# A change to a kernel

A Trainium2 kernel in raw Bass. Each change is traced through the code before it is run; then its result is given, and at the end why.

## The kernel

This version passes the check below. Parts that the changes do not touch are left out, as marked.

~~~python
from contextlib import ExitStack
import concourse.bass as bass
from concourse import mybir
F32 = mybir.dt.float32
F32R = mybir.dt.float32r
BF16 = mybir.dt.bfloat16
ALU = mybir.AluOpType
ACT = mybir.ActivationFunctionType
ds = bass.ds
P = 128
LN_EPS = 1e-5
RMS_EPS = 1e-6
TILES = 4
GT = TILES * P
def pack_columns(widths):
    at, out = 0, {}
    for name, w in widths:
        out[name] = (at, at + w)
        at += w
    return out, at
def setup_columns(batch, poles, length):
    return pack_columns([("cT", batch), ("residues", poles), ("log_poles", poles), ("d_skip", 1),
                         ("short_w", 9), ("short_b", 3), ("pre_w", 1), ("post_w", 1), ("gate", 2),
                         ("ident", P), ("time", length)])
def weight_columns(hidden):
    return pack_columns([("out", P), ("up_b", 3 * hidden // P)])
def split_columns(ff, hidden):
    return pack_columns([("l1", ff), ("l2", ff), ("up", 3 * hidden), ("gate", P)])
def adaln_block(nc, x, setup, wmod, win, weights, downs, raw, l3w, rows, out, batch, length, poles, ff, hidden):
    TOK = batch * length
    NG = TOK // GT
    NT = TOK // P
    SEQ = GT // length
    FFC = 3
    FW = ff // FFC
    HC = hidden // P
    UP = 3 * hidden // P
    CG = 8
    NCG = P // CG
    PARTS = 3
    REG = PARTS * CG * NT
    HW = 3 * P
    SLOTS = 5
    EARLY = SLOTS - 1
    HALF = CG // 2
    LAST = NCG - 1
# ... lines 47 to 51 left out
    MOD = 7
    RING = 4
    with ExitStack() as ctx:
        def sb(name, shape, dt=F32):
            return ctx.enter_context(nc.sbuf_tensor(name, shape, dt))
        def sem(name):
            return ctx.enter_context(nc.semaphore(name))
        bank = [ctx.enter_context(nc.psum_tensor(f"bank{i}", [P, 512], F32)) for i in range(8)]
        filt_dram = nc.dram_tensor("filter_parts", [P, PARTS * HW], BF16)
        mod_dram = nc.dram_tensor("modulation", [batch, 5 * P], F32)
# ... lines 62 to 80 left out
        with ExitStack() as early:
            def sb1(name, width, dt=F32):
                return early.enter_context(nc.sbuf_tensor(name, [P, width], dt))
            toep_early = sb1("toep_early", EARLY * 2 * half_w, BF16)
            with ExitStack() as phase1_only:
                def sb0(name, width, dt=F32):
                    return phase1_only.enter_context(nc.sbuf_tensor(name, [P, width], dt))
# ... lines 88 to 105 left out
        def C(name):
            return cst[:, sc[name][0]:sc[name][1]]
        def W(name):
            return w_sb[:, wc[name][0]:wc[name][1]]
        ident = C("ident")
        P1_LAG = 4
        wmod_at = TOK - raw_w - 6 * P
        filt_at = wmod_at - 3 * length - PARTS * HW // 2
        filt, filt_r, time = (x2T[:, filt_at + i * length:filt_at + (i + 1) * length] for i in range(3))
        filt_p = x2T[:, wmod_at - PARTS * HW // 2:wmod_at].bitcast(BF16)
        assert filt_at >= GT
        decay = [y_all[:, i * length:(i + 1) * length] for i in range(poles)]
        mod_at = poles * length
        mod_sb = y_all[0:batch, mod_at:mod_at + MOD * P]
        bias2 = y_all[0:batch, mod_at + MOD * P:mod_at + (MOD + 3) * P]
        sign = y_all[0:batch, mod_at + (MOD + 3) * P:mod_at + (MOD + 5) * P]
        taps_row = y_all[:, mod_at + (MOD + 5) * P:mod_at + (MOD + 11) * P]
        win_sb = y_all[:, mod_at + (MOD + 11) * P:mod_at + (MOD + 14) * P]
        raw_sb = x2T[:, TOK - raw_w:TOK]
        wmod_sb = x2T[:, TOK - raw_w - 6 * P:TOK - raw_w]
        names = """down_in setup_in time_in wmod_in win_in raw_in w_in x_in0 x_in1 x_in2 rows_in mod_out filt_out silu mod_mm mod_a mod_b mod_c mod_ready
        half_set decay_done filt_acc filt_zero filt_sum filt_d filt_1 filt_2 filt_3 filt_ready win_scaled w_hi_s w_lo_s gate_set
        mod1_in bn1 mvar1 veps1 rstd1_s cent_s h_s sumsq1_s meps1 rms1_s hnorm_s trh hT_s z_s zx2_s acc_s x2_s tap1 conv_s
        xvT_s trx xv1_s rest_s xv2_s rest_free
        conv_mm y_act y_dve
        yc_s trY yx_s up_mm up_act up_dve outp y2_s sumsq2 meps2 rms2 znorm_s trZ zT_hi zT_lo l3_mm xu_g xu_s ag_s xn_s
        gT_mm gT_s wd_hi wd_lo lo_dve lo_pool down_s ffoT_s trO g_now_s
        bn2 mvar2 veps2 rstd2_s cent2_s h2_s trH h2T_hi h2T_lo router x1_s x0_s fin
        xin_in mod3_in stored""".split()
        S = {n: sem(n) for n in names}
        toep_in = [sem(f"toep_in{i}") for i in range(2 * SLOTS)]
        passed = {str(e.engine): sem(f"passed{i}") for i, e in enumerate((nc.scalar, nc.vector, nc.gpsimd))}
        def toeplitz_half(i):
            t, at = (toep_early, i) if i < 2 * EARLY else (toep_late, i - 2 * EARLY)
            return t[:, at * half_w:(at + 1) * half_w]
        block = ctx.enter_context(nc.Block())
# ... lines 142 to 145 left out
        def hold(engine, name, value):
            engine.wait_ge(S[name], value)
            engine.sem_inc(passed[str(engine.engine)], 1)
        def tok(s, j):
            return res[:, ds(s * GT + j * P, P)]
        def group(s):
            return res[:, ds(s * GT, GT)]
        def by_channel(ap):
            return ap.rearrange("p (j g c) -> p g c j", j=TILES, c=CG)
        def packed(ap):
            return ap.rearrange("p (g c j) -> p g c j", j=TILES, c=CG)
        def xv_part(n, s):
            v = xv[:, :].rearrange("p (g q) -> p g q", q=REG)[:, :, n * CG * NT:(n + 1) * CG * NT]
            return v.rearrange("p g (c t) -> p g c t", t=NT)[:, :, :, ds(s * TILES, TILES)]
        def y_group(s):
            v = y_all.rearrange("p (g q) -> p g q", q=REG // 2)[:, :, 0:CG * NT]
            return v.rearrange("p g (c t) -> p g c t", t=NT)[:, :, :, ds(s * TILES, TILES)]
        def mod_rows(first, count, s):
            v = mod_dram.ap()[ds(s * SEQ, SEQ), first * P:(first + count) * P]
            return bass.AP(tensor=v.tensor, offset=v.offset, ap=[[0, P]] + [list(d) for d in v.ap])
        def mod_tile(t, row, rows, b):
            at = (b * rows + row) * P
            return t[:, at:at + P]
        def per_sequence(t, row, rows):
            v = t[:, :].rearrange("p (b r c) -> p b r c", b=SEQ, r=rows)[:, :, row:row + 1, :]
            return v.to_broadcast([P, SEQ, TILES // SEQ, P])
        def tiles(ap):
            return ap.rearrange("p (b q c) -> p b q c", b=SEQ, c=P)
        def phase1(engine, step, setup_part=None):
            for s in range(P1_LAG):
                step(s, s % 2)
                if setup_part:
                    setup_part(s)
            with engine.Fori(P1_LAG // 2, NG // 2) as h:
                step(h * 2, 0, True)
                step(h * 2 + 1, 1, True)
            for s in range(NG, NG + P1_LAG):
                step(s, s % 2)
        def split_by_dve(g):
            return isinstance(g, int) and g >= NG - 2
        def split_rest(engine, g):
            engine.wait_ge(S["rest_s"], g + 2)
            engine.tensor_copy(xv_part(1, g), packed(rest[:, :])).then_inc(S["xv2_s"], 1)
            engine.wait_ge(S["xv2_s"], g + 1)
            engine.tensor_tensor(xv_part(2, g), packed(rest[:, :]), xv_part(1, g), ALU.subtract).then_inc(S["rest_free"], 1)
        def z_bank(n, odd_step, lag):
            return bank[(1, 5)[(odd_step + lag) % 2] + n]
        def has(s, g_lag, loop):
            return loop or 0 <= s - g_lag < NG
        def phase3(engine, step):
            step(0, True, False)
            step(1, True, True)
            with engine.Fori(2, NG) as s:
                step(s, True, True, done=True)
            step(NG, False, True, done=True)
        CB = bank[3:8]
        Y_ACT, Y_DVE = (SLOTS + 1) // 2, SLOTS // 2
        def all_y(engine):
            engine.wait_ge(S["y_act"], NCG // SLOTS * Y_ACT + 2)
            engine.wait_ge(S["y_dve"], NCG // SLOTS * Y_DVE + 1)
        def copy_y(engine, s):
            engine.tensor_copy(by_channel(yc[:, :]), y_group(s)).then_inc(S["yc_s"], 1)
        BEFORE = 7
        MLP = 2 * FFC
        KS = UP + MLP
        UB = bank[4:8]
        L3B = (bank[0], bank[2])
        SQT = TILES // SEQ
        DVE_FULL = (1, 2, 3, 4, 5)
        LO_POOL = (9,)
        def ffn_place(k):
            return k if k < BEFORE else k + MLP
        FFN_PLACES = [ffn_place(k) for k in range(UP)]
        MLP_PLACES = [BEFORE + j for j in range(MLP)]
        ALL = sorted(FFN_PLACES + MLP_PLACES)
        BY_ACT = set(FFN_PLACES + MLP_PLACES[0::2])
        BY_DVE = set([ffn_place(k) for k in DVE_FULL] + MLP_PLACES[1::2])
        def places(s):
            if isinstance(s, int) and s == 0:
                return MLP_PLACES
            return FFN_PLACES if isinstance(s, int) and s == NG else ALL
        def count(kind, s, q):
            here = sum(1 for i in places(s) if i in kind and i <= q)
            if isinstance(s, int) and s == 0:
                return here
            return sum(1 for i in MLP_PLACES if i in kind) + (s - 1) * len(kind) + here
        def filled(s, q):
            return count(set(ALL), s, q)
        def same_bank_before(s, q):
            here = [i for i in places(s) if i < q and i % 4 == q % 4]
            if here:
                return s, here[-1]
            if isinstance(s, int) and s == 0:
                return None
            return s - 1, [i for i in places(s - 1) if i % 4 == q % 4][-1]
        def slot_used(s, k):
            return (s - 1) * UP + k - RING + 1
        LO_DVE = [k for k in range(UP) if k not in LO_POOL]
        def ring(t, k):
            return t[:, (k % RING) * GT:(k % RING + 1) * GT]
        def low_of_hidden(engine, s, k):
            engine.wait_ge(S["up_act"], count(BY_ACT, s, ffn_place(k)))
            engine.tensor_tensor(ring(hid_lo, k), ring(hid, k), ring(hid_hi, k).bitcast(F32),
                                 ALU.subtract).then_inc(S["lo_pool" if k in LO_POOL else "lo_dve"], 1)
        @block.sync
        def _(sp):
            def row_copies(dst, first, count, partitions):
                src = bass.AP(tensor=rows.tensor, offset=first * P, ap=[[0, partitions], [1, count * P]])
                sp.dma_start(dst, src).then_inc(S["rows_in"], 16)
            sp.dma_start(cst[:, :], setup[:, 0:setup_w - length]).then_inc(S["setup_in"], 16)
            sp.dma_start(wmod_sb, wmod).then_inc(S["wmod_in"], 16)
            sp.dma_start(time, setup[:, setup_w - length:]).then_inc(S["time_in"], 16)
            row_copies(bias2, 0, 3, batch)
            row_copies(taps_row, 3, 6, P)
            sp.dma_start(win_sb, win).then_inc(S["win_in"], 16)
            sp.dma_start(res3[:, 0:P1_LAG * TILES, :], x_tok[:, 0:P1_LAG * TILES, :]).then_inc(S["x_in0"], 16)
            sp.dma_start(raw_sb, raw).then_inc(S["raw_in"], 16)
            sp.wait_ge(S["mod_ready"], 1)
            sp.dma_start(mod_dram.ap(), mod_sb[:, 0:5 * P]).then_inc(S["mod_out"], 16)
            sp.wait_ge(S["mod_out"], 16)
            sp.dma_start(mod1[:, :], mod_rows(0, 2, 0)).then_inc(S["mod1_in"], 16)
            def load_x(first, end, done):
                tiles_of = slice(first * TILES, end * TILES)
                sp.dma_start(res3[:, tiles_of, :], x_tok[:, tiles_of, :]).then_inc(S[done], 16)
            def load_mod1(s):
                sp.wait_ge(S["h_s"], s)
                sp.dma_start(mod1[:, :], mod_rows(0, 2, s)).then_inc(S["mod1_in"], 16)
            load_x(P1_LAG, 2 * P1_LAG, "x_in1")
            load_mod1(1)
            load_x(2 * P1_LAG, NG, "x_in2")
            load_mod1(2)
            sp.dma_start(w_sb[:, :], weights).then_inc(S["w_in"], 16)
            sp.dma_start(l3_sb[:, :], l3w).then_inc(S["w_in"], 16)
            sp.wait_ge(S["filt_ready"], 1)
            sp.dma_start(filt_dram.ap(), filt_p).then_inc(S["filt_out"], 16)
            load_mod1(3)
            sp.wait_ge(S["filt_out"], 16)
            def load_toeplitz(cg, slot, half):
                src = filt_dram.ap()[ds(cg * CG + half * HALF, HALF), 0:1]
                rows = bass.AP(tensor=src.tensor, offset=src.offset, ap=[[1, P], [HW, HALF * PARTS], [1, 2 * P]])
                dst = toeplitz_half(2 * slot + half).rearrange("p (r k) -> p r k", k=2 * P)
                sp.dma_start(dst, rows).then_inc(toep_in[2 * slot + half], 16)
# ... lines 288 to 297 left out
            def refill(r, slot):
                for h in range(2):
                    sp.wait_ge(S["conv_mm"], ((r - 1) * SLOTS + slot) * 2 + h + 1)
                    load_toeplitz(r * SLOTS + slot, slot, h)
# ... lines 302 to 305 left out
            sp.wait_ge(S["conv_mm"], 2 * LAST)
            sp.dma_start(down_raw, downs).then_inc(S["down_in"], 16)
            sp.dma_start(xin3, x_tok[:, 0:TILES, :]).then_inc(S["xin_in"], 16)
            sp.dma_start(mod3[:, :], mod_rows(2, 3, 0)).then_inc(S["mod3_in"], 16)
            def load(s):
                sp.wait_ge(S["xn_s"], SEQ * (s + 1))
                sp.dma_start(xin3, x_tok[:, ds((s + 1) * TILES, TILES), :]).then_inc(S["xin_in"], 16)
                sp.wait_ge(S["h2_s"], s + 1)
                sp.dma_start(mod3[:, :], mod_rows(2, 3, s + 1)).then_inc(S["mod3_in"], 16)
            def store(g):
                sp.wait_ge(S["fin"], g + 1)
                sp.dma_start(out_tok[:, ds(g * TILES, TILES), :], res3[:, ds(g * TILES, TILES), :]).then_inc(S["stored"], 16)
# ... lines 318 to 326 left out
        def _(act):
            act.wait_ge(S["setup_in"], 16)
            act.activation(silu_c[:, :], C("cT"), ACT.Silu).then_inc(S["silu"], 1)
            act.wait_ge(S["time_in"], 16)
            for n in range(poles):
                lp = C("log_poles")[:, n:n + 1]
                act.activation(decay[n], time, ACT.Exp, scale=lp).then_inc(S["decay_done"], 1)
            act.wait_ge(S["raw_in"], 16)
            l12, ups = slice(0, 2 * ff), slice(2 * ff, raw_w)
            act.activation(w_hi[:, l12], raw_sb[:, l12], ACT.Copy, scale=C("post_w"))
# ... lines 337 to 339 left out
            def step(s, odd, loop=False):
                if has(s, 2, loop):
                    hold(act, "rms1_s", s - 1)
                    if has(s, 3, loop):
                        hold(act, "trh", s - 2)
                    for j in range(TILES):
                        i = act.activation(hnorm[:, j * P:(j + 1) * P], tok(s - 2, j), ACT.Copy, scale=rms[:, j:j + 1])
                    i.then_inc(S["hnorm_s"], 1)
                if has(s, 2, loop):
                    act.wait_ge(S["trh"], s - 1)
                    act.activation(hT[odd][:, :], bank[0][:, :], ACT.Copy).then_inc(S["hT_s"], 1)
                if has(s, 1, loop):
                    hold(act, "h_s", s)
                    for j in range(TILES):
                        i = act.activation(bank[7][:, j * P:(j + 1) * P], tok(s - 1, j), ACT.Square, accum_out=sumsq[:, j:j + 1])
                    i.then_inc(S["sumsq1_s"], 1)
                if has(s, 3, loop):
                    for n, (k, dst, scale) in enumerate(((1, acc1, C("short_w")[:, 5:6]), (2, accv, 1.0))):
                        hold(act, "z_s", (s - 3) * 2 + n + 1)
                        if has(s, 4, loop):
                            hold(act, "xvT_s", s - 3)
                        act.activation(dst[:, :], z_bank(n, odd, 3)[:, :], ACT.Identity, scale=scale,
                                       bias=C("short_b")[:, k:k + 1]).then_inc(S["acc_s"], 1)
                if has(s, 3, loop):
                    hold(act, "zx2_s", s - 2)
                    act.activation(x2T[:, ds((s - 3) * GT, GT)], bank[3][:, :], ACT.Identity,
                                   bias=C("short_b")[:, 0:1]).then_inc(S["x2_s"], 1)
                if has(s, 4, loop):
                    hold(act, "trx", s - 3)
                    act.activation(xv_part(0, s - 4), by_channel(bank[4][:, :]), ACT.Copy).then_inc(S["xv1_s"], 1)
            def setup_part(s):
                if s == P1_LAG - 1:
                    act.wait_ge(S["mod_out"], 16)
                    act.wait_ge(S["filt_out"], 16)
                    act.wait_ge(S["win_scaled"], 1)
                    act.wait_ge(S["w_lo_s"], 1)
            phase1(act, step, setup_part)
            def put(cg, b):
                hold(act, "conv_mm", 2 * (cg + 1))
                act.activation(y_all[:, ds(cg * (REG // 2), CG * NT)], CB[b][:, :], ACT.Copy).then_inc(S["y_act"], 1)
            act.activation(gelu_warm[:, :], gate_diff[:, :], ACT.Gelu_apprx_tanh)
            act.sem_inc(S["y_act"], 1)
            with act.Fori(0, NCG // SLOTS) as r:
                for b in range(0, SLOTS, 2):
                    put(r * SLOTS + b, b)
            put(LAST, 0)
            act.wait_ge(S["w_in"], 32)
            act.wait_ge(S["down_in"], 16)
            act.activation(w_down[0][:, :], down_raw, ACT.Copy).then_inc(S["wd_hi"], 1)
            def relu(s, k):
                q = ffn_place(k)
                bias = W("up_b")[:, k:k + 1]
                if k in DVE_FULL:
                    act.wait_ge(S["up_dve"], count(BY_DVE, s, q))
                    act.activation(ring(hid_hi, k), ring(hid, k), ACT.Copy).then_inc(S["up_act"], 1)
                    return
                act.wait_ge(S["up_mm"], filled(s, q))
                if not (isinstance(s, int) and slot_used(s, k) <= 0):
                    act.wait_ge(S["down_s"], slot_used(s, k))
                act.activation(ring(hid, k), UB[q % 4][:, :], ACT.Relu, bias=bias)
                act.activation(ring(hid_hi, k), UB[q % 4][:, :], ACT.Relu, bias=bias).then_inc(S["up_act"], 1)
# ... lines 401 to 439 left out
                    for b in range(SEQ):
                        of_b = slice(b * length, (b + 1) * length)
                        i = act.activation(ffoT[:, of_b], bank[3][:, of_b], ACT.Identity, scale=g_now[:, 2 * b + 1:2 * b + 2],
                                           bias=g_now[:, 2 * b:2 * b + 1])
                    i.then_inc(S["ffoT_s"], 1)
            phase3(act, step3)
        @block.vector
        def _(dve):
            dve.wait_ge(S["setup_in"], 16)
            dve.tensor_tensor(gate_diff[:, :], C("gate")[:, 1:2], C("gate")[:, 0:1], ALU.subtract).then_inc(S["gate_set"], 1)
            dve.wait_ge(S["mod_mm"], 1)
            m = bank[5][0:batch, :]
            m2 = bank[6][0:batch, 0:2 * P]
            def row(n, count=1):
                return mod_sb[:, n * P:(n + count) * P]
            dve.wait_ge(S["rows_in"], 32)
            dve.tensor_scalar(row(0), m[:, P:2 * P], 1.0, None, ALU.add)
            dve.tensor_copy(row(1), m[:, 0:P])
            dve.tensor_scalar(row(3), m2[:, 0:P], 1.0, None, ALU.add)
            dve.tensor_copy(row(4), m[:, 3 * P:4 * P])
            dve.tensor_scalar(sign[:, 0:P], m[:, 2 * P:3 * P], 0.0, 2.0, ALU.is_ge, ALU.mult)
            dve.tensor_scalar(sign[:, P:2 * P], m2[:, P:2 * P], 0.0, 2.0, ALU.is_ge, ALU.mult)
            dve.tensor_copy(row(2), m[:, 2 * P:3 * P])
            dve.tensor_copy(row(6), m2[:, P:2 * P])
            dve.tensor_tensor(bias2[:, 0:P], bias2[:, 0:P], bias2[:, P:2 * P], ALU.add).then_inc(S["mod_a"], 1)
            dve.wait_ge(S["mod_a"], 1)
            dve.tensor_tensor(bias2[:, 0:P], bias2[:, 0:P], bias2[:, 2 * P:3 * P], ALU.add)
            dve.tensor_scalar(sign, sign, -1.0, None, ALU.add)
            for n in (2, 6):
                i = dve.scalar_tensor_tensor(row(n), row(n), -1.0, row(n), ALU.mult, ALU.max)
            i.then_inc(S["mod_b"], 1)
            dve.wait_ge(S["mod_b"], 1)
            for n, at_s in ((2, 0), (6, P)):
                i = dve.scalar_tensor_tensor(row(n), row(n), 0.25, sign[:, at_s:at_s + P], ALU.max, ALU.mult)
            i.then_inc(S["mod_c"], 1)
            dve.wait_ge(S["mod_c"], 1)
            dve.tensor_tensor(row(5), row(6), bias2[:, 0:P], ALU.mult).then_inc(S["mod_ready"], 1)
            acc = (filt, filt_r)
            for n in range(poles):
                dve.wait_ge(S["decay_done"], n + 1)
                r = C("residues")[:, n:n + 1]
                if n < 2:
                    dve.tensor_scalar(acc[n], decay[n], r, None, ALU.mult).then_inc(S["filt_acc"], 1)
                else:
                    dve.wait_ge(S["filt_acc"], n - 1)
                    dve.scalar_tensor_tensor(acc[n % 2], decay[n], r, acc[n % 2], ALU.mult, ALU.add).then_inc(S["filt_acc"], 1)
            dve.wait_ge(S["filt_acc"], poles)
            dve.tensor_tensor(filt, filt, filt_r, ALU.add).then_inc(S["filt_sum"], 1)
            dve.wait_ge(S["filt_sum"], 1)
            dve.tensor_tensor(filt[:, 0:1], filt[:, 0:1], C("d_skip"), ALU.add).then_inc(S["filt_d"], 1)
            def scale_win():
                dve.wait_ge(S["win_in"], 16)
                dve.wait_ge(S["rows_in"], 32)
                dve.tensor_scalar(win_x1[:, :], win_sb[:, P:2 * P], C("pre_w"), None, ALU.mult)
                for k in range(3):
                    for n, at_w in enumerate((0, 2 * P)):
                        at = (3 * n + k) * P
                        i = dve.scalar_tensor_tensor(win_taps[:, at:at + P], win_sb[:, at_w:at_w + P], C("pre_w"), taps_row[:, at:at + P],
                                                     ALU.mult, ALU.mult)
                i.then_inc(S["win_scaled"], 1)
                dve.wait_ge(S["gT_mm"], 1)
                for k in range(2):
                    i = dve.tensor_copy(gT[:, :].rearrange("p (b k) -> p k b", k=2)[:, k, :], bank[4][:, k * batch:(k + 1) * batch])
                i.then_inc(S["gT_s"], 1)
            def split_filter():
                taps = [filt_p[:, n * HW + P - 1:n * HW + P - 1 + length] for n in range(PARTS)]
                dve.wait_ge(S["filt_zero"], 1)
                dve.wait_ge(S["filt_d"], 1)
                dve.tensor_copy(taps[0], filt).then_inc(S["filt_1"], 1)
                dve.wait_ge(S["filt_1"], 1)
                dve.tensor_tensor(filt_r, filt, taps[0], ALU.subtract).then_inc(S["filt_2"], 1)
                dve.wait_ge(S["filt_2"], 1)
                dve.tensor_copy(taps[1], filt_r).then_inc(S["filt_3"], 1)
                dve.wait_ge(S["filt_3"], 1)
                dve.tensor_tensor(taps[2], filt_r, taps[1], ALU.subtract).then_inc(S["filt_ready"], 1)
            high = w_hi[:, :].bitcast(F32)
            def split_weights():
                dve.wait_ge(S["w_hi_s"], 1)
                dve.scalar_tensor_tensor(w_lo[:, 0:2 * ff], raw_sb[:, 0:2 * ff], C("post_w"), high[:, 0:2 * ff], ALU.mult, ALU.subtract)
                dve.scalar_tensor_tensor(w_lo[:, raw_w:], high[:, raw_w:], -1.0, gate_diff[:, :].to_broadcast([P, P]), ALU.mult, ALU.add)
                dve.tensor_tensor(w_lo[:, 2 * ff:raw_w], raw_sb[:, 2 * ff:], high[:, 2 * ff:raw_w], ALU.subtract).then_inc(S["w_lo_s"], 1)
            def normalise(s, dst, cent, rows, scale_row, shift_row, tag, rstd_tag, meanwhile=None):
                for j in range(TILES):
                    i = dve.scalar_tensor_tensor(cent(j), tok(s, j), mv[:, 2 * j:2 * j + 1],
                                                 mod_tile(rows, scale_row[0], scale_row[1], j * P // length),
                                                 ALU.subtract, ALU.mult)
                i.then_inc(S[tag], 1)
                if meanwhile:
                    meanwhile()
                dve.wait_ge(S[tag], s + 1)
                dve.wait_ge(S[rstd_tag], s + 1)
                for j in range(TILES):
                    i = dve.scalar_tensor_tensor(dst(j), cent(j), rstd[:, j:j + 1],
                                                 mod_tile(rows, shift_row[0], shift_row[1], j * P // length),
                                                 ALU.mult, ALU.add)
                return i
            def statistics(s, bn, mvar):
                for j in range(TILES):
                    i = dve.bn_stats(stats[:, 6 * j:6 * j + 6], tok(s, j))
                i.then_inc(S[bn], 1)
                aggregate(s, bn, mvar)
            def aggregate(s, bn, mvar):
                hold(dve, bn, s + 1)
                for j in range(TILES):
                    i = dve.bn_aggr(mv[:, 2 * j:2 * j + 2], stats[:, 6 * j:6 * j + 6])
                i.then_inc(S[mvar], 1)
                dve.wait_ge(S[mvar], s + 1)
            def step(s, odd, loop=False):
                if has(s, 0, loop):
                    dve.wait_ge(S["x_in0"], 16)
                    if loop:
                        dve.wait_ge(S["x_in1"], 16)
                        dve.wait_ge(S["x_in2"], 16)
                    statistics(s, "bn1", "mvar1")
                if has(s, 3, loop):
                    def tap(lag):
                        v = acc1[:, :].rearrange("p (b t) -> p b t", t=length)[:, :, lag:length]
                        z = z_bank(0, odd, 3)[:, :].rearrange("p (b t) -> p b t", t=length)[:, :, 0:length - lag]
                        return dve.scalar_tensor_tensor(v, z, C("short_w")[:, 5 - lag:6 - lag], v, ALU.mult, ALU.add)
                    dve.wait_ge(S["acc_s"], (s - 3) * 2 + 1)
                    tap(1).then_inc(S["tap1"], 1)
                    dve.wait_ge(S["tap1"], s - 2)
                    tap(2).then_inc(S["conv_s"], 1)
                if has(s, 4, loop):
                    dve.wait_ge(S["xv1_s"], s - 3)
                    dve.wait_ge(S["rest_free"], s - 3)
                    dve.tensor_tensor(packed(rest[:, :]), by_channel(bank[4][:, :]), xv_part(0, s - 4),
                                      ALU.subtract).then_inc(S["rest_s"], 1)
                    if split_by_dve(s - 4):
                        split_rest(dve, s - 4)
                if has(s, 0, loop):
                    dve.wait_ge(S["mod1_in"], (s + 1) * 16)
                    normalise(s, lambda j: tok(s, j), lambda j: tok(s, j), mod1, (0, 2), (1, 2), "cent_s", "rstd1_s").then_inc(S["h_s"], 1)
            dve.sem_inc(S["rest_s"], 1)
            def setup_part(s):
                if s < 3:
                    (scale_win, split_filter, split_weights)[s]()
            phase1(dve, step, setup_part)
            def put(cg, b):
                dve.wait_ge(S["conv_mm"], 2 * (cg + 1))
                dve.tensor_copy(y_all[:, ds(cg * (REG // 2), CG * NT)], CB[b][:, :]).then_inc(S["y_dve"], 1)
            dve.sem_inc(S["y_dve"], 1)
            with dve.Fori(0, NCG // SLOTS) as r:
                for b in range(1, SLOTS, 2):
                    put(r * SLOTS + b, b)
            all_y(dve)
            copy_y(dve, 0)
            def relu(s, k):
                q = ffn_place(k)
                dve.wait_ge(S["up_mm"], filled(s, q))
                if not (isinstance(s, int) and slot_used(s, k) <= 0):
                    dve.wait_ge(S["down_s"], slot_used(s, k))
                dve.tensor_scalar(ring(hid, k), UB[q % 4][:, :], W("up_b")[:, k:k + 1], 0.0, ALU.add, ALU.max).then_inc(S["up_dve"], 1)
            def low_part(parts, src, done):
                dve.tensor_tensor(parts[1][:, :], src, parts[0][:, :].bitcast(F32), ALU.subtract).then_inc(S[done], 1)
            def finish(g):
                dve.wait_ge(S["trO"], g + 1)
                dve.tensor_tensor(group(g), group(g), bank[0][:, :], ALU.add).then_inc(S["fin"], 1)
            def step3(s, mixer, ffn, done=False):
                if mixer:
                    dve.wait_ge(S["trY"], s + 1)
                    dve.tensor_tensor(yx[:, :], bank[0][:, :], x2T[:, ds(s * GT, GT)], ALU.mult).then_inc(S["yx_s"], 1)
                if ffn:
                    dve.wait_ge(S["router"], s)
                    for h in range(2):
                        i = dve.scalar_tensor_tensor(h2T1[h][:, :], bank[1][:, :], 0.0, h2T[h][:, :].bitcast(F32), ALU.is_gt, ALU.mult)
                    i.then_inc(S["x1_s"], 1)
                if mixer:
                    dve.wait_ge(S["outp"], s + 1)
                    dve.tensor_tensor(y2[:, :], bank[2][:, :], group(s), ALU.add).then_inc(S["y2_s"], 1)
                if isinstance(s, int) and s == 0:
                    dve.wait_ge(S["wd_hi"], 1)
# ... lines 612 to 627 left out
                if mixer:
                    for n in range(FFC):
# ... lines 630 to 632 left out
                        m = mlp[:, n * GT:(n + 1) * GT]
                        dve.tensor_tensor(m, UB[q % 4][0:FW, :], m, ALU.mult).then_inc(S["up_dve"], 1)
                if ffn:
                    low_of_hidden(dve, s, 7)
                if mixer:
                    dve.wait_ge(S["xu_s"], s + 1)
                    def add_mlp(b):
                        dve.wait_ge(S["ag_s"], SEQ * s + b + 1)
                        dve.tensor_tensor(res[:, ds(s * GT + b * length, length)], y2[:, b * length:(b + 1) * length],
                                          xin[:, b * length:(b + 1) * length], ALU.add).then_inc(S["xn_s"], 1)
                    for b in range(SEQ):
                        dve.wait_ge(S["l3_mm"], SEQ * s + b + 1)
                        dve.tensor_tensor(tiles(y2[:, :])[:, b], tiles(L3B[b][:, :])[:, b], per_sequence(mod3, 0, 3)[:, b],
                                          ALU.mult).then_inc(S["ag_s"], 1)
                        add_mlp(b)
                        hold(dve, "xn_s", SEQ * s + b + 1)
# ... lines 649 to 652 left out
                    normalise(s, lambda j: hn2[:, j * P:(j + 1) * P], lambda j: cent2[:, j * P:(j + 1) * P], mod3, (1, 3), (2, 3),
                              "cent2_s", "rstd2_s", (lambda: low_of_hidden(dve, s, 8)) if ffn else None).then_inc(S["h2_s"], 1)
                elif ffn:
                    low_of_hidden(dve, s, 8)
                if ffn:
                    for k in (10, 11):
                        low_of_hidden(dve, s, k)
                if mixer:
                    dve.wait_ge(S["h2T_hi"], s + 1)
                    low_part(h2T, bank[1][:, :], "h2T_lo")
            phase3(dve, step3)
            finish(NG - 1)
        @block.gpsimd
        def _(pool):
            pool.sem_inc(S["rest_free"], 1)
            pool.memset(filt_p, 0.0).then_inc(S["filt_zero"], 1)
            pool.memset(half[:, :], -0.5).then_inc(S["half_set"], 1)
            pool.wait_ge(S["half_set"], 1)
            pool.wait_ge(S["mod_out"], 16)
            def inverse_root(dst, src, mul, eps, mid, done, n):
                pool.tensor_scalar(dst, src, mul, eps, ALU.mult, ALU.add).then_inc(S[mid], 1)
                pool.wait_ge(S[mid], n)
                pool.tensor_tensor(dst, dst, half[:, :], ALU.pow).then_inc(S[done], 1)
            var = mv[:, :].rearrange("p (j k) -> p j k", k=2)[:, :, 1]
            def rms_scale(s, loop):
                hold(pool, "sumsq1_s", s)
                if has(s, 2, loop):
                    hold(pool, "hnorm_s", s - 1)
                inverse_root(rms[:, :], sumsq[:, :], 1.0 / P, RMS_EPS, "meps1", "rms1_s", s)
            def step(s, odd, loop=False):
                if isinstance(s, int) and 0 < s < P1_LAG:
                    rms_scale(s, loop)
                if has(s, 0, loop):
                    hold(pool, "mvar1", s + 1)
                    if has(s, 1, loop):
                        hold(pool, "h_s", s)
                    inverse_root(rstd[:, :], var, 1.0, LN_EPS, "veps1", "rstd1_s", s + 1)
                if has(s, 1, loop) and not (isinstance(s, int) and s < P1_LAG):
                    rms_scale(s, loop)
                if has(s, 3, loop):
                    pool.wait_ge(S["conv_s"], s - 2)
                    pool.wait_ge(S["acc_s"], (s - 2) * 2)
                    if has(s, 4, loop):
                        pool.wait_ge(S["trx"], s - 3)
                    a, v, dst = (t[:, :].rearrange("p (j t) -> p j t", t=P) for t in (acc1, accv, xvT))
                    pool.tensor_tensor(dst[:, :, ::-1], a, v, ALU.mult).then_inc(S["xvT_s"], 1)
                if has(s, 4, loop) and not split_by_dve(s - 4):
                    split_rest(pool, s - 4)
            phase1(pool, step)
            def step3(s, mixer, ffn, done=False, last=False):
# ... lines 703 to 713 left out
                if mixer:
                    pool.wait_ge(S["mod3_in"], (s + 1) * 16)
                    pool.wait_ge(S["xin_in"], (s + 1) * 16)
                    pool.tensor_tensor(tiles(cent2[:, :]), tiles(y2[:, :]), per_sequence(mod3, 0, 3), ALU.mult).then_inc(S["xu_g"], 1)
                    pool.wait_ge(S["xu_g"], s + 1)
                    pool.tensor_tensor(xin[:, :], xin[:, :], cent2[:, :], ALU.add).then_inc(S["xu_s"], 1)
                    if not last:
                        if isinstance(s, int) and s == 0:
                            all_y(pool)
                        pool.wait_ge(S["trY"], s + 1)
# ... lines 724 to 730 left out
            step3(1, True, True)
            with pool.Fori(2, NG - 1) as s:
                step3(s, True, True, done=True)
            step3(NG - 1, True, True, done=True, last=True)
            step3(NG, False, True, done=True)
        @block.tensor
        def _(pe):
            pe.wait_ge(S["silu"], 1)
            pe.wait_ge(S["wmod_in"], 16)
            pe.matmul(bank[5][0:batch, :], silu_c[:, :], wmod_sb[:, 0:512], start=True, stop=True)
            pe.matmul(bank[6][0:batch, 0:256], silu_c[:, :], wmod_sb[:, 512:768], start=True, stop=True).then_inc(S["mod_mm"], 1)
            pe.wait_ge(S["mod_ready"], 1)
            for k, row in enumerate((5, 6)):
                i = pe.transpose(bank[4][:, k * batch:(k + 1) * batch], mod_sb[:, row * P:(row + 1) * P], ident[0:batch, 0:batch])
            i.then_inc(S["gT_mm"], 1)
            pe.wait_ge(S["win_scaled"], 1)
            pe.wait_ge(S["gT_s"], 1)
            def transposes(dst, src):
                for j in range(TILES):
                    i = pe.transpose(dst[:, j * P:(j + 1) * P], src[:, j * P:(j + 1) * P], ident)
                return i
            def by_sequence(ap):
                return ap.rearrange("p (b t) -> p b t", t=length)
            def with_taps(dst, h, first):
                for lag in range(3):
                    at = (first + 2 - lag) * P
                    i = pe.matmul(by_sequence(dst[:, :])[:, :, lag:], win_taps[:, at:at + P],
                                  by_sequence(h[:, :])[:, :, 0:length - lag], start=lag == 0, stop=lag == 2,
                                  skip_group_check=True)
                return i
            def step(s, odd, loop=False):
                if has(s, 2, loop):
                    pe.wait_ge(S["hnorm_s"], s - 1)
                    if has(s, 3, loop):
                        pe.wait_ge(S["hT_s"], s - 2)
                    transposes(bank[0], hnorm).then_inc(S["trh"], 1)
                if has(s, 4, loop):
                    pe.wait_ge(S["xvT_s"], s - 3)
                    pe.wait_ge(S["rest_s"], s - 3)
                    transposes(bank[4], xvT).then_inc(S["trx"], 1)
                if has(s, 3, loop):
                    if has(s, 4, loop):
                        pe.wait_ge(S["x2_s"], s - 3)
                    with_taps(bank[3], hT[1 - odd], 0).then_inc(S["zx2_s"], 1)
                if has(s, 2, loop):
                    pe.wait_ge(S["hT_s"], s - 1)
                    if has(s, 4, loop):
                        pe.wait_ge(S["conv_s"], s - 3)
                    pe.matmul(z_bank(0, odd, 2)[:, :], win_x1[:, :], hT[odd][:, :], start=True, stop=True).then_inc(S["z_s"], 1)
                    if has(s, 4, loop):
                        pe.wait_ge(S["acc_s"], (s - 3) * 2)
                    with_taps(z_bank(1, odd, 2), hT[odd], 3).then_inc(S["z_s"], 1)
# ... lines 783 to 785 left out
            def convolve(r, slot):
# ... lines 787 to 791 left out
                for c in range(CG):
                    if c % HALF == 0:
                        pe.wait_ge(toep_in[2 * slot + c // HALF], (r + 1) * 16)
                    T = toeplitz_half(2 * slot + c // HALF)
# ... lines 796 to 813 left out
            pe.wait_ge(S["w_lo_s"], 1)
            pe.wait_ge(S["w_in"], 32)
            def bank_free(s, q):
                before = same_bank_before(s, q)
                if before is None:
                    return
                if before[1] in BY_DVE:
                    pe.wait_ge(S["up_dve"], count(BY_DVE, *before))
                else:
                    pe.wait_ge(S["up_act"], count(BY_ACT, *before))
            def split_matmul(dst, column, width, src):
                for w, x, first, last in ((w_hi, src[0], True, False), (w_hi, src[1], False, False), (w_lo, src[0], False, True)):
                    i = pe.matmul(dst, w[:, column:column + width], x[:, :], start=first, stop=last)
                return i
            def up(s, first, end=None):
                for k in range(first, end or first + 1):
                    q = ffn_place(k)
                    bank_free(s, q)
                    split_matmul(UB[q % 4][:, :], fc["up"][0] + k * P, P, (h2T, h2T1, h2T0)[k // HC]).then_inc(S["up_mm"], 1)
            def down(s, k):
                if k in LO_POOL:
                    pe.wait_ge(S["lo_pool"], (s - 1) * len(LO_POOL) + LO_POOL.index(k) + 1)
                else:
                    pe.wait_ge(S["lo_dve"], (s - 1) * len(LO_DVE) + LO_DVE.index(k) + 1)
                hi, lo = (w[:, k * P:(k + 1) * P] for w in w_down)
                for w, x, n in ((hi, hid_hi, 0), (hi, hid_lo, 1), (lo, hid_hi, 2)):
                    i = pe.matmul(bank[3][:, :], w, ring(x, k), start=k == 0 and n == 0, stop=k == UP - 1 and n == 2)
                i.then_inc(S["down_s"], 1)
            def transpose_output(g):
                pe.wait_ge(S["ffoT_s"], g + 1)
                transposes(bank[0], ffoT).then_inc(S["trO"], 1)
# ... lines 845 to 911 left out
def kernel(**inputs):
# ... lines 913 to 918 left out
    poles, ff, hidden = a["attn_residues"].shape[1], a["attn_l1_w"].shape[0], a["ffn_sw1"].shape[1]
    f = np.float32
    def chunks(w, rows):
        return w.reshape(-1, rows, w.shape[-1]).transpose(1, 0, 2).reshape(rows, -1)
# ... lines 923 to 941 left out
    aps = {k: nc.dram_tensor(k, v.shape, mybir.dt.from_np(v.dtype), kind="ExternalInput").ap() for k, v in arrays.items()}
    out = nc.dram_tensor("out", (batch * length, d), F32, kind="ExternalOutput").ap()
# ... lines 944 to 948 left out
~~~

## The check

Each version is built for the chip and then run in the instruction-level simulator with its race detector on. The run must end, and the outputs must be finite and agree with the reference within bounds. A version can fail by a data race, a semaphore race, a deadlock, NaN or inf, wrong values, a read of memory that it has not written, or a refusal by the build. The simulator fills memory that was never written with NaN and refuses most reads of bytes that still belong to an earlier tile.

## Change 1, to the kernel above

~~~diff
--- before.py
+++ after.py
@@ -123,7 +123,7 @@
         win_sb = y_all[:, mod_at + (MOD + 11) * P:mod_at + (MOD + 14) * P]
         raw_sb = x2T[:, TOK - raw_w:TOK]
         wmod_sb = x2T[:, TOK - raw_w - 6 * P:TOK - raw_w]
-        names = """down_in setup_in time_in wmod_in win_in raw_in w_in x_in0 x_in1 x_in2 rows_in mod_out filt_out silu mod_mm mod_a mod_b mod_c mod_ready
+        names = """down_in setup_in time_in wmod_in win_in raw_in w_in x_in0 x_in1 x_in2 rows_in mod_out filt_out silu mod_mm mod01_ready mod01_out mod_a mod_b mod_c mod_ready
         half_set decay_done filt_acc filt_zero filt_sum filt_d filt_1 filt_2 filt_3 filt_ready win_scaled w_hi_s w_lo_s gate_set
         mod1_in bn1 mvar1 veps1 rstd1_s cent_s h_s sumsq1_s meps1 rms1_s hnorm_s trh hT_s z_s zx2_s acc_s x2_s tap1 conv_s
         xvT_s trx xv1_s rest_s xv2_s rest_free
@@ -260,10 +260,12 @@
             sp.dma_start(win_sb, win).then_inc(S["win_in"], 16)
             sp.dma_start(res3[:, 0:P1_LAG * TILES, :], x_tok[:, 0:P1_LAG * TILES, :]).then_inc(S["x_in0"], 16)
             sp.dma_start(raw_sb, raw).then_inc(S["raw_in"], 16)
+            sp.wait_ge(S["mod01_ready"], 1)
+            sp.dma_start(mod_dram.ap()[:, 0:2 * P], mod_sb[:, 0:2 * P]).then_inc(S["mod01_out"], 16)
+            sp.wait_ge(S["mod01_out"], 16)
+            sp.dma_start(mod1[:, :], mod_rows(0, 2, 0)).then_inc(S["mod1_in"], 16)
             sp.wait_ge(S["mod_ready"], 1)
-            sp.dma_start(mod_dram.ap(), mod_sb[:, 0:5 * P]).then_inc(S["mod_out"], 16)
-            sp.wait_ge(S["mod_out"], 16)
-            sp.dma_start(mod1[:, :], mod_rows(0, 2, 0)).then_inc(S["mod1_in"], 16)
+            sp.dma_start(mod_dram.ap()[:, 2 * P:], mod_sb[:, 2 * P:5 * P]).then_inc(S["mod_out"], 16)
             def load_x(first, end, done):
                 tiles_of = slice(first * TILES, end * TILES)
                 sp.dma_start(res3[:, tiles_of, :], x_tok[:, tiles_of, :]).then_inc(S[done], 16)
@@ -369,9 +371,10 @@
                     act.activation(xv_part(0, s - 4), by_channel(bank[4][:, :]), ACT.Copy).then_inc(S["xv1_s"], 1)
             def setup_part(s):
                 if s == P1_LAG - 1:
+                    act.wait_ge(S["mod01_out"], 16)
                     act.wait_ge(S["mod_out"], 16)
                     act.wait_ge(S["filt_out"], 16)
-                    act.wait_ge(S["win_scaled"], 1)
+                    act.wait_ge(S["win_scaled"], 2)
                     act.wait_ge(S["w_lo_s"], 1)
             phase1(act, step, setup_part)
             def put(cg, b):
@@ -452,9 +455,9 @@
             m2 = bank[6][0:batch, 0:2 * P]
             def row(n, count=1):
                 return mod_sb[:, n * P:(n + count) * P]
+            dve.tensor_scalar(row(0), m[:, P:2 * P], 1.0, None, ALU.add)
+            dve.tensor_copy(row(1), m[:, 0:P]).then_inc(S["mod01_ready"], 1)
             dve.wait_ge(S["rows_in"], 32)
-            dve.tensor_scalar(row(0), m[:, P:2 * P], 1.0, None, ALU.add)
-            dve.tensor_copy(row(1), m[:, 0:P])
             dve.tensor_scalar(row(3), m2[:, 0:P], 1.0, None, ALU.add)
             dve.tensor_copy(row(4), m[:, 3 * P:4 * P])
             dve.tensor_scalar(sign[:, 0:P], m[:, 2 * P:3 * P], 0.0, 2.0, ALU.is_ge, ALU.mult)
@@ -475,22 +478,24 @@
             dve.wait_ge(S["mod_c"], 1)
             dve.tensor_tensor(row(5), row(6), bias2[:, 0:P], ALU.mult).then_inc(S["mod_ready"], 1)
             acc = (filt, filt_r)
-            for n in range(poles):
-                dve.wait_ge(S["decay_done"], n + 1)
-                r = C("residues")[:, n:n + 1]
-                if n < 2:
-                    dve.tensor_scalar(acc[n], decay[n], r, None, ALU.mult).then_inc(S["filt_acc"], 1)
-                else:
-                    dve.wait_ge(S["filt_acc"], n - 1)
-                    dve.scalar_tensor_tensor(acc[n % 2], decay[n], r, acc[n % 2], ALU.mult, ALU.add).then_inc(S["filt_acc"], 1)
-            dve.wait_ge(S["filt_acc"], poles)
-            dve.tensor_tensor(filt, filt, filt_r, ALU.add).then_inc(S["filt_sum"], 1)
-            dve.wait_ge(S["filt_sum"], 1)
-            dve.tensor_tensor(filt[:, 0:1], filt[:, 0:1], C("d_skip"), ALU.add).then_inc(S["filt_d"], 1)
+            def sum_poles(first, end):
+                for n in range(first, end):
+                    dve.wait_ge(S["decay_done"], n + 1)
+                    r = C("residues")[:, n:n + 1]
+                    if n < 2:
+                        dve.tensor_scalar(acc[n], decay[n], r, None, ALU.mult).then_inc(S["filt_acc"], 1)
+                    else:
+                        dve.wait_ge(S["filt_acc"], n - 1)
+                        dve.scalar_tensor_tensor(acc[n % 2], decay[n], r, acc[n % 2], ALU.mult, ALU.add).then_inc(S["filt_acc"], 1)
+                if end == poles:
+                    dve.wait_ge(S["filt_acc"], poles)
+                    dve.tensor_tensor(filt, filt, filt_r, ALU.add).then_inc(S["filt_sum"], 1)
+                    dve.wait_ge(S["filt_sum"], 1)
+                    dve.tensor_tensor(filt[:, 0:1], filt[:, 0:1], C("d_skip"), ALU.add).then_inc(S["filt_d"], 1)
             def scale_win():
                 dve.wait_ge(S["win_in"], 16)
                 dve.wait_ge(S["rows_in"], 32)
-                dve.tensor_scalar(win_x1[:, :], win_sb[:, P:2 * P], C("pre_w"), None, ALU.mult)
+                dve.tensor_scalar(win_x1[:, :], win_sb[:, P:2 * P], C("pre_w"), None, ALU.mult).then_inc(S["win_scaled"], 1)
                 for k in range(3):
                     for n, at_w in enumerate((0, 2 * P)):
                         at = (3 * n + k) * P
@@ -545,7 +550,7 @@
                 i.then_inc(S[mvar], 1)
                 dve.wait_ge(S[mvar], s + 1)
             def step(s, odd, loop=False):
-                if has(s, 0, loop):
+                if has(s, 0, loop) and not (isinstance(s, int) and s == 0):
                     dve.wait_ge(S["x_in0"], 16)
                     if loop:
                         dve.wait_ge(S["x_in1"], 16)
@@ -571,9 +576,19 @@
                     dve.wait_ge(S["mod1_in"], (s + 1) * 16)
                     normalise(s, lambda j: tok(s, j), lambda j: tok(s, j), mod1, (0, 2), (1, 2), "cent_s", "rstd1_s").then_inc(S["h_s"], 1)
             dve.sem_inc(S["rest_s"], 1)
+            EARLY_POLES = 6
             def setup_part(s):
-                if s < 3:
-                    (scale_win, split_filter, split_weights)[s]()
+                if s == 0:
+                    sum_poles(0, EARLY_POLES)
+                elif s == 1:
+                    sum_poles(EARLY_POLES, poles)
+                elif s == 2:
+                    split_filter()
+                    split_weights()
+            dve.wait_ge(S["x_in0"], 16)
+            statistics(0, "bn1", "mvar1")
+            scale_win()
+            dve.sem_inc(S["rest_s"], 1)
             phase1(dve, step, setup_part)
             def put(cg, b):
                 dve.wait_ge(S["conv_mm"], 2 * (cg + 1))
@@ -668,7 +683,6 @@
             pool.memset(filt_p, 0.0).then_inc(S["filt_zero"], 1)
             pool.memset(half[:, :], -0.5).then_inc(S["half_set"], 1)
             pool.wait_ge(S["half_set"], 1)
-            pool.wait_ge(S["mod_out"], 16)
             def inverse_root(dst, src, mul, eps, mid, done, n):
                 pool.tensor_scalar(dst, src, mul, eps, ALU.mult, ALU.add).then_inc(S[mid], 1)
                 pool.wait_ge(S[mid], n)
@@ -743,7 +757,7 @@
             for k, row in enumerate((5, 6)):
                 i = pe.transpose(bank[4][:, k * batch:(k + 1) * batch], mod_sb[:, row * P:(row + 1) * P], ident[0:batch, 0:batch])
             i.then_inc(S["gT_mm"], 1)
-            pe.wait_ge(S["win_scaled"], 1)
+            pe.wait_ge(S["win_scaled"], 2)
             pe.wait_ge(S["gT_s"], 1)
             def transposes(dst, src):
                 for j in range(TILES):
~~~

### Trace

1. The diff, in order.
 - Names: new semaphores `mod01_ready`, `mod01_out`.
 - SP: the store to `mod_dram` splits into columns 0:2P and 2P:5P. The first `mod1` load moves between them, and SP's wait on `mod_out` goes.
 - ACT `setup_part`: a wait on `mod01_out` is added and `win_scaled` is awaited at 2.
 - DVE modulation: rows 0 and 1 move above the `rows_in` wait and increment `mod01_ready`.
 - DVE filter: the pole sum becomes `sum_poles(first, end)`, touching `filt`, `filt_r`, `decay`.
 - `scale_win`: the `win_x1` write increments `win_scaled`.
 - DVE `step`: statistics are skipped at integer s == 0.
 - DVE `setup_part`: reordered, with `statistics(0)`, `scale_win()` and a `dve.sem_inc(S["rest_s"], 1)` before `phase1`.
 - Pool: `pool.wait_ge(S["mod_out"], 16)` is removed.
 - PE: `win_scaled` is awaited at 2.

2. Modulation rows. Bank 5 is complete at `mod_mm` 1, which DVE awaits first. Row 0 and row 1 do not read `bias2` or `taps_row`, so the `rows_in` wait is not needed for them. The increment sits on the second of two DVE writes, and the Trainium skill's VectorE page says that after a DVE op the next does not start until the pipeline empties unless it is not held; ScalarE/VectorE queues are strict FIFO per the PSUM page. Is the DMA's source complete at `mod01_ready` 1? Both writes precede the increment in a FIFO queue, so yes.

3. DRAM traffic. Columns 0:256 are written by the first store and read by `mod_rows(0, 2, s)`; SP waits `mod01_out` 16 before the first of these reads, and later `load_mod1` calls follow on SP. Columns 256:640 go out under `mod_out`, disjoint from the `mod1` reads. They are read by `mod_rows(2, 3, 0)` after SP waits `conv_mm` 2*LAST. Who orders that read after the store? ACT waits `mod_out` 16 in `setup_part(3)` before its phase-1 loop, and the loop's `xv1_s` output feeds the convolution. `convolve` is partly left out, but the mixer input is produced behind that ACT wait by every printed path: PE itself in step 5 needs `acc_s`, which ACT increments later than it. The read is closed by that chain.

4. `mod_sb` rows lie in `y_all`; later writes there are those through `xv_part` from step 4 on, ACT's behind its two waits and the others behind `acc_s` counts that ACT raises after them, and `put`, after `conv_mm`, hence also behind ACT's two waits. The source bytes of both stores are safe.

5. Pool's removed wait. The pool's next instructions hold on `mvar1` 1, then `inverse_root` writes `rstd`. No read of `mod_dram` or `mod_sb` exists on Pool's printed phase-1 lines; `half` is still guarded by `half_set`. This one closes.

6. `win_scaled`. DVE increments it to 1 on `win_x1` and to 2 on the last of six `win_taps` writes. PE and ACT await 2, so all seven are covered. Does `scale_win` deadlock on `gT_mm`? PE needs `mod_ready`, which DVE has already issued, and nothing else on PE stands before the transposes. No cycle.

7. Step 0 statistics. `statistics(0)` raises `bn1` and `mvar1` to 1 before `phase1`; `step(0)` skips it but still runs `normalise`, which waits `mod1_in` 16 and `rstd1_s` 1. Step 1 raises them to 2 with its own `x_in0` wait. Counts match.

8. `sum_poles(0, 6)` then `sum_poles(6, poles)`: n = 6 waits `filt_acc` 5, which pole 4 satisfies. The value of `poles` comes from an unprinted shape; with more than 6 the final block runs once. `split_filter` follows at s = 2 with `filt_d` 1. `x2T` group 0 (columns 0 to 511) is written at step 3, and `filt_at >= GT` keeps it off the filter.

9. `rest_s`. The line `dve.sem_inc(S["rest_s"], 1)` stands as context after `step`, and another is added after `scale_win()`. Is one removed? The hunk removes only the two `setup_part` lines. So `rest_s` is 2 before `phase1`, where the earlier version had 1.

10. What does the count mean? DVE's write of `rest` for group g brought it from g+1 to g+2 before; `split_rest` waits `g + 2`, exactly that write. Now group g's write brings it from g+2 to g+3. At g = 0 the wait for 2 is met by the two plain increments. At g = 5 it is met after group 4's write.

11. Does another wait order Pool's read of `rest` after DVE's write at step 4? Pool's step 4: `mvar1` 5 (DVE before the write), `h_s` 4 (DVE's step 3), `sumsq1_s` 4, `hnorm_s` 3, `conv_s` 2 (DVE's `tap(2)` in step 4, issued before the `rest` write), `acc_s` 4, `trx` 1 (PE). Then the `xvT` multiply, then `split_rest(pool, 0)`. DVE's write needs `xv1_s` 1, from ACT after `trx` 1. Every Pool wait names an event earlier than the write, and `rest_s` 2 no longer names it.

12. So `tensor_copy(xv_part(1, 0), packed(rest))` on Pool and DVE's `tensor_tensor(packed(rest), ...)` on the same bytes are unordered, on every schedule. Whether Pool reads before, during or after the write is only timing: its multiply of 512 columns runs alongside ACT's `xv1` and DVE's subtract. If it reads first, the bytes are unwritten and NaN could follow, but the race is there either way. It recurs for each group that Pool splits.

13. PE's use. At step 5 PE waits `rest_s` 2 before overwriting bank 4; that too no longer names group 0's read. It also waits `xvT_s` 2, and Pool's step 5 held `h_s` 5, which DVE increments after that `rest` read of bank 4. So bank 4 stays ordered through Pool.

14. The DVE-only splits (g of NG-2 and on) follow the write on the same engine; the weak wait there leaves a same-engine read-after-write of `rest` without its semaphore, which the VectorE page warns can be stale.

15. Ranking: the second `rest_s` increment certainly frees Pool's read of `rest` one group too soon, the first time at step 4. The forecast is a data race on `rest`; NaN or an unwritten read is a less likely first report.

Verdict before the run: it fails with a data race (chance of passing: 4 in 100).

### Result

The version read memory that it had not written, or went out of bounds.

~~~text
RuntimeError: Attempt to read data for sbuf tensor rest (id: 34) accessed memory that's uninitialized
~~~

## Trying a fix

Steps 9 to 12 found it. The message names `rest`, uninitialized: at group 0 Pool's `split_rest` passes `rest_s` 2 on DVE's two plain increments, before DVE's first write of `rest`. The added increment after `scale_win()` is surplus; removing it restores `g + 2` for both Pool and PE.

~~~diff
--- before.py
+++ after.py
@@ -589,5 +589,4 @@
             statistics(0, "bn1", "mvar1")
             scale_win()
-            dve.sem_inc(S["rest_s"], 1)
             phase1(dve, step, setup_part)
             def put(cg, b):
~~~

With one plain increment, `rest_s` reaches `g + 2` only at DVE's write for group g. Pool's read of `rest` and its write of `xv` then follow that write, and PE's wait names it again. No count falls short, since the earlier version also began at 1. The remaining risk is a fault hidden behind this one in the split modulation store, the moved filter sums or Pool's removed `mod_out` wait; the printed waits order all three. Chance of passing: 90 in 100.

The patched version passed the check.

The passing run confirms that the surplus `rest_s` increment was the fault and that the rest of the change holds with it; the patched version was not run on a chip. The patch cures the fault and gives up nothing. Deleting the older increment after `step` would mend the same count. The forecast's "the printed waits order all three" is too strong: the later `mod3` read rests on `conv_mm`, whose increments stand in left-out lines.

## Why change 1 failed

The deciding rule is the code's own count: `split_rest` waits `engine.wait_ge(S["rest_s"], g + 2)`, and that names group g's write only if exactly one plain increment comes before `phase1`. In the original kernel the single increment after `step` protected these lines. A chip would be harmed too: engines synchronize only through semaphores, so Pool could split stale bytes of `rest` (not run).

The trace in hindsight. The cause was found in steps 9 to 12; the ranking in step 15 was wrong. It called NaN or an unwritten read "a less likely first report". Step 12 called the order "only timing" without weighing it. After `trx`, DVE's subtract still needs ACT's `xv1_s`, while Pool has only its `xvT` multiply left before `split_rest`, and `rest` has no printed write before group 0's subtract. An unwritten read was thus a plain candidate for the first report. The lines do not fix the timing, so a race report was possible but not the surer one.

Step 13 is false. It says that bank 4 stays ordered because Pool's step 5 held `h_s` 5. But `xvT_s` first rises in Pool's step 3, so the `xvT_s` 2 that PE awaits in step 5 comes from Pool's step 4, which held only `h_s` 4 and waited for `conv_s` 2, both raised before the subtract. PE's `hnorm_s` 4 and `hT_s` 3 in that step do not follow the subtract either. On the printed lines PE's overwrite of bank 4 is therefore also unordered against DVE's read of it for group 0, a further effect of the extra increment.

Step 14's same-engine read for the last groups is another effect of that increment, absent from the patched version. Step 2's answer stands, since its increment sits on the later of two writes in one in-order queue. The drain that it also cites is no proof that the data is visible, as the VectorE page of the Trainium skill itself warns.

To carry over. When a change moves a priming `sem_inc`, check that the old one is gone and recount which write each wait now names. If the first wait falls ahead of the buffer's first write, weigh an unwritten read beside a race.
